# A change to a kernel

A Trainium2 kernel in raw Bass. Each change is traced through the code before it is run; then its result is given, and at the end why.

## The inputs

The reference program's inputs, by name, type and shape:

~~~text
x: float32 [4, 256, 256]
ctx_1024: float32 [4, 256, 128]
g_xattn: float32 [1]
g_ffn: float32 [1]
L0_xattn_Wq: float32 [128, 128]
L0_xattn_bq: float32 [128]
L0_xattn_Wk: float32 [128, 128]
L0_xattn_bk: float32 [128]
L0_ffn_gate_w: float32 [64, 256]
L0_ffn_mask_up_w: float32 [8, 256, 8]
L0_ffn_gate_proj_w: float32 [8, 176, 256]
L0_ffn_up_proj_w: float32 [8, 176, 256]
L0_ffn_down_proj_w: float32 [8, 256, 176]
L0_ffn_inv_map: int32 [8, 8]
~~~

## The kernel

This version passes the check below. Parts that the changes do not touch are left out, as marked.

~~~python
from contextlib import ExitStack
import numpy as np
import concourse.bass as bass
from concourse import mybir
ALU = mybir.AluOpType
ACT = mybir.ActivationFunctionType
AX = mybir.AxisListType
F32 = mybir.dt.float32
F16 = mybir.dt.float16
I32 = mybir.dt.int32
P = 128
B, L, D = 4, 256, 256
C = 128
E, G, GS, INNER = 64, 8, 8, 176
T = B * L // P
TB = L // P
KD = D // P
CH = 512
NCH = B * L // CH
TC = CH // P
BC = CH // L
GI = G * INNER
NJ = GI // P
SG = 5
COPY = SG * GS
BASE = (0, G - SG)
SPLIT = 6
SC_SCALE = 256.0
EPS = 1e-5
TINY = 2.0 ** -40
EDGE = SPLIT * P
# ... lines 32 to 40 left out
K_ID, K_NEG, K_IOTA, K_END = 0, P, P + 1, P + 2
# ... lines 42 to 52 left out
def block_kernel(nc, ctxT, x, wqkT, bqk, gates, gateT, upT, downT, maskgwT, inv_map, consts, ind, out):
    with ExitStack() as ctx:
        def sb(name, shape, dt=F32):
            return ctx.enter_context(nc.sbuf_tensor(name, shape, dt))
        def sem(name):
            return ctx.enter_context(nc.semaphore(name))
        ctx_sb = sb("ctx_sb", [P, B * L])
        wqk_sb, bqk_sb = sb("wqk_sb", [P, 2, C]), sb("bqk_sb", [P, 2])
        gates_sb, tg = sb("gates_sb", [P, 2]), sb("tg", [P, 2])
        cst = sb("cst", [P, K_END])
        x_sb = sb("x_sb", [P, T, D])
        w_all = sb("w_all", [P, 2 * KD * GI])
        w32 = [w_all[:, w * KD * GI:(w + 1) * KD * GI].rearrange("p (k j) -> p k j", k=KD) for w in range(2)]
        w_hi = [sb("gate_hi", [P, KD, GI], F16), sb("up_hi", [P, KD, GI], F16)]
        w_lo = [sb("gate_lo", [P, KD, GI], F16), sb("up_lo", [P, KD, GI], F16)]
        down32 = sb("down32", [P, NJ, D])
        down_hl = sb("down_hl", [P, NJ, 2, D], F16)
        mg32 = sb("mg32", [P, KD, 2 * E])
# ... lines 71 to 76 left out
        inv_i, inv_f, inv_n = sb("inv_i", [E, E], I32), sb("inv_f", [E, E]), sb("inv_n", [E, E])
        onehot = sb("onehot", [E, E])
        id16 = sb("id16", [P, P], F16)
        ind32, ind16 = sb("ind32", [2 * G, GI]), sb("ind16", [P, GI], F16)
        qT, kT = sb("qT", [P, B * L]), sb("kT", [P, B * L])
        xh1 = sb("xh1", [P, T, D])
        stats, mv = sb("stats", [P, TC, 6]), sb("mv", [P, T, 2])
        stats2, mv2 = sb("stats2", [P, TC, 6]), sb("mv2", [P, T, 2])
        half = sb("half", [P, TC])
        var1, rstd1 = sb("var1", [P, T]), sb("rstd1", [P, T])
        var2, rstd2 = sb("var2", [P, T]), sb("rstd2", [P, T])
        rmax, rsum, rinv = sb("rmax", [P, T]), sb("rsum", [P, T]), sb("rinv", [P, T])
        att = sb("att", [P, T, L])
# ... lines 90 to 100 left out
        sck = sb("sck", [P, T, 2 * G], F16)
        stkT = sb("stkT", [P, 2, B * L], F16)
        sckT = sb("sckT", [P, B * L], F16)
        silu, act32 = sb("silu", [P, 2, CH]), sb("act32", [P, 2, CH])
        a_hi = w_all[:, :].bitcast(F16).rearrange("p (c n) -> p c n", c=NJ)
        a_lo = sb("a_lo", [P, NJ, B * L], F16)
        bank = [ctx.enter_context(nc.psum_tensor(f"bank{i}", [P, 512], F32)) for i in range(8)]
        QK = (4, 5)
        ENERGY = (0, 2, 1, 3)
        XH1T = (1, 3, 1, 3)
        MIX = (0, 2, 6, 7)
        ROUTE, ROUTE_T = 6, 7
        GATE, UP, SCAL = (0, 1), (2, 3), (4, 5)
        ld = {n: sem("ld_" + n) for n in ("ctx0", "ctx1", "wqk", "bqk", "gates", "cst", "ind", "x0", "x1", "mg", "inv",
                                           "gate0", "gate1", "up0", "up1", "down")}
        s_mv1, s_mv2, s_rstd2 = sem("mv1_ready"), sem("mv2_ready"), sem("rstd2_ready")
        s_stk0 = sem("stack_ends_cleared")
        s_zero, s_id16, s_ind16 = sem("zeroed"), sem("id16_ready"), sem("ind16_ready")
        s_tg = sem("gates_tanh")
        s_q, s_k, s_qc, s_kc = sem("q_ready"), sem("k_ready"), sem("q_copied"), sem("k_copied")
        s_rstd1, s_xh1 = sem("rstd1_ready"), sem("xh1_ready")
        s_e, s_rmax, s_exp, s_att = sem("energy_ready"), sem("rowmax_ready"), sem("exp_ready"), sem("att_ready")
        s_attT, s_attTc = sem("attT_ready"), sem("attT_copied")
        s_xhT, s_xhTc = sem("xh1T_ready"), sem("xh1T_copied")
        s_xm, s_x1, s_xh2 = sem("xm_ready"), sem("x1_ready"), sem("xh2_ready")
# ... lines 126 to 129 left out
        s_stk, s_stT, s_stTc = sem("stack_ready"), sem("stackT_ready"), sem("stackT_copied")
        s_onehot = sem("onehot_ready")
        s_whi = [sem("gate_hi_ready"), sem("up_hi_ready")]
        s_wlo = [sem("gate_lo_ready"), sem("up_lo_ready")]
        s_dhi, s_dlo = sem("down_hi_ready"), sem("down_lo_ready")
        s_mghi, s_mglo, s_pad = sem("mask_gw_hi_ready"), sem("mask_gw_lo_ready"), sem("pad_ready")
        s_mup, s_muhi, s_mu = sem("mu_psum_ready"), sem("mu_hi_ready"), sem("mu_ready")
# ... lines 137 to 141 left out
        SEG = mu_segments()
        DOWN_PIECES = [(n * NJ // 4, (n + 1) * NJ // 4) for n in range(4)]
        MU_BANK = (4, 5)
        WARM_UP = 8
        ident = cst[:, K_ID:K_ID + P]
        neg_mu = cst[:, K_NEG:K_NEG + 1]
        xv = x.rearrange("b (t p) d -> p (b t) d", p=P)
# ... lines 149 to 151 left out
        block = ctx.enter_context(nc.Block())
        @block.sync
        def _(sp):
            sp.dma_start(wqk_sb[:, :, :], wqkT.rearrange("p (w c) -> p w c", w=2)).then_inc(ld["wqk"], 16)
            sp.dma_start(x_sb[:, 0:TC, :], xv[:, 0:TC, :]).then_inc(ld["x0"], 16)
            sp.dma_start(cst[:, :], consts).then_inc(ld["cst"], 16)
            sp.dma_start(mg32[:, :, :], maskgwT.rearrange("(k p) e -> p k e", p=P)).then_inc(ld["mg"], 16)
            for piece, cols in enumerate((slice(0, EDGE), slice(EDGE, GI))):
                if piece == 1:
                    sp.dma_start(ctx_sb[:, CH:], ctxT[:, CH:]).then_inc(ld["ctx1"], 16)
                    sp.dma_start(x_sb[:, TC:T, :], xv[:, TC:T, :]).then_inc(ld["x1"], 16)
                for w, (name, src) in enumerate((("gate", gateT), ("up", upT))):
                    sp.dma_start(w32[w][:, :, cols], src.rearrange("(k p) j -> p k j", p=P)[:, :, cols]
                                 ).then_inc(ld[f"{name}{piece}"], 16)
            sp.dma_start(down32[:, :, :], downT.rearrange("(c p) d -> p c d", p=P)).then_inc(ld["down"], 16)
            with sp.Fori(0, T) as t:
                sp.wait_ge(s_out, t + 1)
                sp.dma_start(ov[:, bass.ds(t, 1), :], x_sb[:, bass.ds(t, 1), :]).then_inc(s_st, 16)
            sp.wait_ge(s_st, 16 * T)
        @block.tensor
        def _(pe):
# ... lines 173 to 176 left out
            def project(ch):
                n = slice(ch * CH, (ch + 1) * CH)
                pe.matmul(bank[QK[1]][:, :], wqk_sb[:, 1, :], ctx_sb[:, n], start=True, stop=True).then_inc(s_k, 1)
                pe.matmul(bank[QK[0]][:, :], wqk_sb[:, 0, :], ctx_sb[:, n], start=True, stop=True).then_inc(s_q, 1)
            def energy(b):
                for t in range(TB):
                    m = b * L + t * P
                    i = pe.matmul(bank[ENERGY[b]][:, t * L:(t + 1) * L], qT[:, m:m + P], kT[:, b * L:(b + 1) * L],
                                  start=True, stop=True)
                i.then_inc(s_e, 1)
            def transpose_batch(b, src, dst_bank, done):
                for k in range(KD):
                    for t in range(TB):
                        i = pe.transpose(dst_bank[:, k * L + t * P:k * L + (t + 1) * P],
                                         src[:, b * TB + t, k * P:(k + 1) * P], ident)
                i.then_inc(done, 1)
            def xh1_transpose(b):
                pe.wait_ge(s_xh1, TB * (b + 1))
                transpose_batch(b, xh1, bank[XH1T[b]], s_xhT)
            def att_transpose(b):
                pe.wait_ge(s_att, TB * (b + 1))
                transpose_batch(b, att, bank[ENERGY[b]], s_attT)
            def mix(b):
                pe.wait_ge(s_attTc, b + 1)
                pe.wait_ge(s_xhTc, b + 1)
                for t in range(TB):
                    for k in range(KD):
                        i = pe.matmul(bank[MIX[b]][:, t * L:(t + 1) * L], xh1T[:, b % 2, k, t * P:(t + 1) * P],
                                      attT[:, b, k, :], start=(k == 0), stop=(k == KD - 1))
                i.then_inc(s_xm, 1)
            def xh2_transpose(b):
                pe.wait_ge(s_xh2, b + 1)
                transpose_batch(b, xh2, bank[MIX[b]], s_x2T)
            def logits(ch):
                if ch == 0:
                    pe.wait_ge(s_mglo, 1)
                pe.wait_ge(s_x2lo, BC * (ch + 1))
                for t in range(TC):
                    m = slice(ch * CH + t * P, ch * CH + (t + 1) * P)
                    dst = bank[ROUTE][:, t * E:(t + 1) * E]
                    for k in range(KD):
                        pe.matmul(dst, xT_lo[:, k, m], gw_lo[:, k, :], start=(k == 0), stop=False)
                        i = split_mm(dst, xT_hi[:, k, m], xT_lo[:, k, m], gw_hi[:, k, :], gw_lo[:, k, :],
                                     False, k == KD - 1)
                i.then_inc(s_lg, 1)
            def we_transpose(ch):
                pe.wait_ge(s_we, ch + 1)
                for t in range(TC):
                    i = pe.transpose(bank[ROUTE_T][0:E, t * P:(t + 1) * P], we[:, ch * TC + t, :], ident)
                i.then_inc(s_weT, 1)
            def gather(ch):
                if ch == 0:
                    pe.wait_ge(s_onehot, 1)
                pe.wait_ge(s_weTc, ch + 1)
                for t in range(TC):
                    i = pe.matmul(bank[ROUTE][:, t * E:(t + 1) * E],
                                  weT[:, ch * CH + t * P:ch * CH + (t + 1) * P], onehot[:, :],
                                  start=True, stop=True)
                i.then_inc(s_fl, 1)
# ... lines 236 to 246 left out
            def mu_segment(n):
                s, slot, a, z = SEG[n]
                if n == 0:
                    pe.wait_ge(s_pad, 2)
                    pe.wait_ge(s_qc, 2)
                    pe.wait_ge(s_kc, 2)
                if n in (0, SG):
                    for w in range(2):
                        pe.wait_ge(s_wlo[w], 1 + s)
                if n >= 2:
                    pe.wait_ge(s_mu, n - 1)
                for w in range(2):
                    dst = bank[MU_BANK[n % 2]][:, w * INNER:w * INNER + z - a]
                    for k in range(KD):
                        i = split_mm(dst, pad_window(pad_hi, k, s, slot), pad_window(pad_lo, k, s, slot),
                                     w_hi[w][:, k, a:z], w_lo[w][:, k, a:z], k == 0, k == KD - 1)
                i.then_inc(s_mup, 1)
            def tile_x(ch, w, c, par, used):
                if used is not None:
                    pe.wait_ge((s_silu, s_a)[w], used)
                n, col = slice(ch * CH, (ch + 1) * CH), bass.ds(c * P, P)
                for k in range(KD):
                    split_mm(bank[(GATE, UP)[w][par]][:, :], w_hi[w][:, k, col], w_lo[w][:, k, col],
                             xT_hi[:, k, n], xT_lo[:, k, n], k == 0, False)
            def tile_soft(ch, w, c, s, par):
                n, col = slice(ch * CH, (ch + 1) * CH), bass.ds(c * P, P)
                pe.matmul(bank[(GATE, UP)[w][par]][:, :], mu[:, w, col], stkT[:, s, n],
                          start=False, stop=True).then_inc((s_g, s_u)[w], 1)
            def tile_scalar(ch, c, par):
                n, col = slice(ch * CH, (ch + 1) * CH), bass.ds(c * P, P)
                pe.matmul(bank[SCAL[par]][:, :], ind16[:, col], sckT[:, n], start=True, stop=True).then_inc(s_sc, 1)
            def unit(ch, c, s, par, used):
                for w in range(2):
                    tile_x(ch, w, c, par, used)
                    tile_soft(ch, w, c, s, par)
                tile_scalar(ch, c, par)
            pe.wait_ge(s_zero, 1)
            for _ in range(WARM_UP):
                pe.matmul(bank[7][:, :], sckT[:, 0:P], sckT[:, 0:CH], start=True, stop=True)
            pe.wait_ge(ld["wqk"], 16)
            pe.wait_ge(ld["ctx0"], 16)
            project(0)
            pe.wait_ge(s_kc, 1)
            pe.wait_ge(s_qc, 1)
            energy(0)
            energy(1)
            pe.wait_ge(ld["cst"], 16)
            xh1_transpose(0)
            xh1_transpose(1)
            pe.wait_ge(ld["ctx1"], 16)
            project(1)
            att_transpose(0)
            att_transpose(1)
            mix(0)
            mix(1)
            pe.wait_ge(s_kc, 2)
            pe.wait_ge(s_qc, 2)
            energy(2)
            energy(3)
            mu_segment(0)
            xh2_transpose(0)
            xh2_transpose(1)
            mu_segment(1)
            logits(0)
            tile_x(0, 0, 0, 0, None)
            tile_x(0, 1, 0, 0, None)
            pe.wait_ge(s_exp, 3 * TB)
            xh1_transpose(2)
            we_transpose(0)
            pe.wait_ge(s_exp, 4 * TB)
            xh1_transpose(3)
            mu_segment(2)
            gather(0)
            mu_segment(3)
            mu_segment(4)
            pe.wait_ge(s_xhTc, 3)
# ... lines 323 to 374 left out
            with pe.Fori(1, TC // 2) as i:
                for h in range(2):
                    down_tile(2 * i + h, h, 2 * i + h - 1)
            pe.wait_ge(s_ahi, NCH * NJ)
            pe.wait_ge(s_alo, NCH * NJ)
            with pe.Fori(TC // 2, T // 2) as i:
                for h in range(2):
                    down_tile(2 * i + h, h, 2 * i + h - 1)
        @block.scalar
        def _(act):
            act.dma_start(ctx_sb[:, 0:CH], ctxT[:, 0:CH]).then_inc(ld["ctx0"], 16)
            act.dma_start(bqk_sb[:, :], bqk).then_inc(ld["bqk"], 16)
            act.dma_start(gates_sb[:, :], gates.partition_broadcast(P)).then_inc(ld["gates"], 16)
            act.dma_start(inv_i[:, :], inv_map.partition_broadcast(E)).then_inc(ld["inv"], 16)
            act.dma_start(ind32[:, :], ind).then_inc(ld["ind"], 16)
            def q_copy(ch):
                act.wait_ge(s_q, ch + 1)
                act.activation(qT[:, ch * CH:(ch + 1) * CH], bank[QK[0]][:, :], ACT.Identity,
                               bias=bqk_sb[:, 0:1]).then_inc(s_qc, 1)
            def exps(b):
                act.wait_ge(s_rmax, b + 1)
                for t in range(b * TB, (b + 1) * TB):
                    act.activation(att[:, t, :], bank[ENERGY[b]][:, (t % TB) * L:(t % TB + 1) * L], ACT.Exp,
                                   bias=rmax[:, t:t + 1], accum_out=rsum[:, t:t + 1]).then_inc(s_exp, 1)
            def attT_copy(b):
                act.wait_ge(s_attT, b + 1)
                act.copy(attT[:, b, :, :].rearrange("p k m -> p (k m)"), bank[ENERGY[b]][:, :]).then_inc(s_attTc, 1)
            def xh1T_copy(b):
                act.wait_ge(s_xhT, b + 1)
                if b >= 2:
                    act.wait_ge(s_xm, b - 1)
                act.copy(xh1T[:, b % 2, :, :].rearrange("p k n -> p (k n)"), bank[XH1T[b]][:, :]
                         ).then_inc(s_xhTc, 1)
            def x2_hi(b):
                act.wait_ge(s_x2T, b + 1)
                act.copy(xT_hi[:, :, b * L:(b + 1) * L],
                         bank[MIX[b]][:, :].rearrange("p (k n) -> p k n", k=KD)).then_inc(s_x2hi, 1)
            def logit_exps(ch):
                act.wait_ge(s_lmax, ch + 1)
                for t in range(TC):
                    n = ch * TC + t
                    act.activation(score[:, n, :], bank[ROUTE][:, t * E:(t + 1) * E], ACT.Exp,
                                   bias=lmax[:, n:n + 1], accum_out=lsum[:, n:n + 1]).then_inc(s_lexp, 1)
            def weT_copy(ch):
                act.wait_ge(s_weT, ch + 1)
                act.copy(weT[:, ch * CH:(ch + 1) * CH], bank[ROUTE_T][0:E, :]).then_inc(s_weTc, 1)
            def flat_exp(ch):
                act.wait_ge(s_fl, ch + 1)
                act.activation(fexp[:, ch * TC:(ch + 1) * TC, :].rearrange("p t e -> p (t e)"),
                               bank[ROUTE][:, 0:TC * E], ACT.Exp).then_inc(s_fexp, 1)
# ... lines 425 to 432 left out
            def weight_hi(w, piece):
                act.wait_ge(ld[f"{('gate', 'up')[w]}{piece}"], 16)
                cols = (slice(0, EDGE), slice(EDGE, GI))[piece]
                act.copy(w_hi[w][:, :, cols], w32[w][:, :, cols]).then_inc(s_whi[w], 1)
# ... lines 437 to 439 left out
            def mu_high(n):
                s, slot, a, z = SEG[n]
                act.wait_ge(s_mup, n + 1)
                if n >= 2:
                    act.wait_ge(s_mu, n - 1)
                act.copy(mu_hi[:, n % 2, :, 0:z - a],
                         bank[MU_BANK[n % 2]][:, 0:2 * INNER].rearrange("p (w j) -> p w j", w=2)[:, :, 0:z - a]
                         ).then_inc(s_muhi, 1)
            def activate(n, c, par, tok, used):
# ... lines 449 to 451 left out
                act.activation(silu[:, par, :], bank[GATE[par]][:, :], ACT.Silu).then_inc(s_silu, 1)
                act.wait_ge(s_a, n + 1)
                act.copy(a_hi[:, c, tok], act32[:, par, :]).then_inc(s_ahi, 1)
            act.wait_ge(ld["gates"], 16)
            act.activation(tg[:, :], gates_sb[:, :], ACT.Tanh).then_inc(s_tg, 1)
            act.wait_ge(ld["bqk"], 16)
            q_copy(0)
            act.wait_ge(ld["mg"], 16)
            act.copy(mg_hi[:, :, :], mg32[:, :, :]).then_inc(s_mghi, 1)
            exps(0)
            exps(1)
            xh1T_copy(0)
            xh1T_copy(1)
            attT_copy(0)
            attT_copy(1)
            weight_hi(0, 0)
            q_copy(1)
            weight_hi(1, 0)
            exps(2)
            exps(3)
            mu_high(0)
            x2_hi(0)
            x2_hi(1)
            weight_hi(0, 1)
            mu_high(1)
            logit_exps(0)
            act.wait_ge(ld["cst"], 16)
            act.copy(id16[:, :], ident).then_inc(s_id16, 1)
            xh1T_copy(2)
            weT_copy(0)
            xh1T_copy(3)
            mu_high(2)
            flat_exp(0)
            mu_high(3)
            weight_hi(1, 1)
            mu_high(4)
            attT_copy(2)
            attT_copy(3)
            act.wait_ge(ld["ind"], 16)
            act.wait_ge(s_zero, 2)
            act.copy(ind16[0:2 * G, :], ind32[:, :]).then_inc(s_ind16, 1)
            mu_high(5)
            mu_high(6)
            stack_copy(0)
            mu_high(7)
            mu_high(8)
            for c in range(NJ):
# ... lines 499 to 506 left out
                if c < len(DOWN_PIECES):
                    if c == 0:
                        act.wait_ge(ld["down"], 16)
                    down_hi(c)
            tok1 = slice(CH, 2 * CH)
# ... lines 512 to 517 left out
        def _(pool):
            def clear(tile):
                return pool.memset(tile.bitcast(F32) if tile.dtype == F16 else tile, 0.0)
            def reciprocal_root(var, rstd, src, ch, ready, done):
                r = slice(ch * TC, (ch + 1) * TC)
                pool.wait_ge(ready, ch + 1)
                step(pool.tensor_scalar(var[:, r], src[:, r, 1], EPS, None, ALU.add))
                pool.tensor_tensor(rstd[:, r], var[:, r], half[:, :], ALU.pow).then_inc(done, 1)
            steps = [0]
            def step(instruction):
                steps[0] += 1
                instruction.then_inc(pool_step, 1)
                pool.wait_ge(pool_step, steps[0])
            def weight_lo(w, piece):
                pool.wait_ge(s_whi[w], piece + 1)
                cols = (slice(0, EDGE), slice(EDGE, GI))[piece]
                pool.tensor_tensor(w_lo[w][:, :, cols], w32[w][:, :, cols], w_hi[w][:, :, cols],
                                   ALU.subtract).then_inc(s_wlo[w], 1)
            def activation_low(n, c, par, tok):
                pool.wait_ge(s_ahi, n + 1)
                pool.tensor_tensor(a_lo[:, c, tok], act32[:, par, :], a_hi[:, c, tok],
                                   ALU.subtract).then_inc(s_alo, 1)
            clear(sckT[:, :]).then_inc(s_zero, 1)
            step(pool.memset(half[:, :], -0.5))
            clear(pad_hi[:, :, :, :].rearrange("p k s w -> p (k s w)"))
            step(clear(pad_lo[:, :, :, :].rearrange("p k s w -> p (k s w)")))
            pool.memset(stk[:, :, :, 3 * COPY:], 0.0).then_inc(s_stk0, 1)
            reciprocal_root(var1, rstd1, mv, 0, s_mv1, s_rstd1)
            pool.wait_ge(s_mghi, 1)
            pool.tensor_tensor(mg_lo[:, :, :], mg32[:, :, :], mg_hi[:, :, :], ALU.subtract).then_inc(s_mglo, 1)
            pool.wait_ge(s_mglo, 1)
            for pad, mask in ((pad_hi, mask_hi), (pad_lo, mask_lo)):
                for s, first in ((0, 0), (1, 1)):
                    for k in range(KD):
                        g0 = BASE[s] + first
                        dst = pad[:, k, s, :].rearrange("p (g w) -> p g w", w=P)[:, first:SG, 0:3 * COPY]
                        dst = dst.rearrange("p g (r c) -> p g r c", r=3)[:, :, :, 0:GS]
                        src = mask[:, k, g0 * GS:(g0 + SG - first) * GS].rearrange("p (g a i) -> p g a i", a=1, i=GS)
                        i = pool.tensor_copy(dst, src.to_broadcast([P, SG - first, 3, GS]))
                i.then_inc(s_pad, 1)
            clear(ind16[:, :]).then_inc(s_zero, 1)
            weight_lo(1, 0)
            reciprocal_root(var2, rstd2, mv2, 0, s_mv2, s_rstd2)
            reciprocal_root(var1, rstd1, mv, 1, s_mv1, s_rstd1)
            weight_lo(1, 1)
            for c in range(NJ):
                if c == 3:
                    reciprocal_root(var2, rstd2, mv2, 1, s_mv2, s_rstd2)
                activation_low(c, c, c % 2, slice(0, CH))
                if 4 <= c < 4 + len(DOWN_PIECES):
                    n = c - 4
                    pool.wait_ge(s_dhi, n + 1)
                    d = slice(*DOWN_PIECES[n])
                    pool.tensor_tensor(down_hl[:, d, 1, :], down32[:, d, :], down_hl[:, d, 0, :],
                                       ALU.subtract).then_inc(s_dlo, 1)
            tok1 = slice(CH, 2 * CH)
            with pool.Fori(0, NJ // 2) as i:
                for h in range(2):
                    activation_low(2 * i + (NJ + h), bass.ds(2 * i + h, 1), (NJ + h) % 2, tok1)
            activation_low(2 * NJ - 1, NJ - 1, (2 * NJ - 1) % 2, tok1)
        @block.vector
        def _(dve):
            steps = [0]
            def step(instruction):
                steps[0] += 1
                instruction.then_inc(dve_step, 1)
                dve.wait_ge(dve_step, steps[0])
            def statistics(mean_var, stat, ch, tiles, done):
                for t in tiles:
                    i = dve.bn_stats(stat[:, t % TC, :], x_sb[:, t, :])
                step(i)
                for t in tiles:
                    i = dve.bn_aggr(mean_var[:, t, :], stat[:, t % TC, :])
                if done is not None:
                    i.then_inc(done, 1)
            def statistics1(ch):
                dve.wait_ge(ld[f"x{ch}"], 16)
                statistics(mv, stats, ch, range(ch * TC, (ch + 1) * TC), s_mv1)
            def normalise1(b):
                dve.wait_ge(s_rstd1, b // BC + 1)
                for t in range(b * TB, (b + 1) * TB):
                    dve.tensor_scalar(xh1[:, t, :], x_sb[:, t, :], mv[:, t, 0:1], rstd1[:, t:t + 1],
                                      ALU.subtract, ALU.mult).then_inc(s_xh1, 1)
            def k_copy(ch):
                dve.wait_ge(s_k, ch + 1)
                dve.tensor_scalar(kT[:, ch * CH:(ch + 1) * CH], bank[QK[1]][:, :], bqk_sb[:, 1:2], None,
                                  ALU.add).then_inc(s_kc, 1)
            def row_max(b):
                dve.wait_ge(s_e, b + 1)
                dve.tensor_reduce(rmax[:, b * TB:(b + 1) * TB],
                                  bank[ENERGY[b]][:, :].rearrange("p (t n) -> p t n", t=TB), AX.X, ALU.max,
                                  negate=True).then_inc(s_rmax, 1)
            def scale_att(b):
                dve.wait_ge(s_exp, (b + 1) * TB)
                step(dve.reciprocal(rinv[:, b * TB:(b + 1) * TB], rsum[:, b * TB:(b + 1) * TB]))
                for t in range(b * TB, (b + 1) * TB):
                    dve.tensor_scalar(att[:, t, :], att[:, t, :], rinv[:, t:t + 1], tg[:, 0:1],
                                      ALU.mult, ALU.mult).then_inc(s_att, 1)
            def residual(b):
                r = slice(b * TB, (b + 1) * TB)
                dve.wait_ge(s_xm, b + 1)
                step(dve.tensor_tensor(x_sb[:, r, :].rearrange("p t d -> p (t d)"), bank[MIX[b]][:, :],
                                       x_sb[:, r, :].rearrange("p t d -> p (t d)"), ALU.add))
                statistics(mv2, stats2, b // BC, range(b * TB, (b + 1) * TB), s_mv2 if b % BC == BC - 1 else None)
            def normalise2(b):
                dve.wait_ge(s_rstd2, b // BC + 1)
                for t in range(b * TB, (b + 1) * TB):
                    i = dve.tensor_scalar(xh2[:, t, :], x_sb[:, t, :], mv2[:, t, 0:1], rstd2[:, t:t + 1],
                                          ALU.subtract, ALU.mult)
                i.then_inc(s_xh2, 1)
            def x2_lo(b):
                dve.wait_ge(s_x2hi, b + 1)
                dve.tensor_tensor(xT_lo[:, :, b * L:(b + 1) * L],
                                  bank[MIX[b]][:, :].rearrange("p (k n) -> p k n", k=KD),
                                  xT_hi[:, :, b * L:(b + 1) * L], ALU.subtract).then_inc(s_x2lo, 1)
            def logit_max(ch):
                dve.wait_ge(s_lg, ch + 1)
                dve.tensor_reduce(lmax[:, ch * TC:(ch + 1) * TC],
                                  bank[ROUTE][:, 0:TC * E].rearrange("p (t e) -> p t e", t=TC), AX.X, ALU.max,
                                  negate=True).then_inc(s_lmax, 1)
# ... lines 638 to 651 left out
            def slot_softmax(ch):
# ... lines 653 to 667 left out
                if ch == 0:
                    dve.wait_ge(s_stk0, 1)
                dve.tensor_scalar(sck[:, r, 0:G], scal[:, r, :], SC_SCALE, None, ALU.mult)
                for s in range(2):
# ... lines 672 to 677 left out
                    dve.tensor_tensor(stk[:, r, s, 2 * COPY:3 * COPY], src, stk[:, r, s, 0:COPY], ALU.subtract)
                dve.scalar_tensor_tensor(sck[:, r, G:2 * G], scal[:, r, :], SC_SCALE, sck[:, r, 0:G],
                                         ALU.mult, ALU.subtract).then_inc(s_stk, 1)
            def weight_lo(w, piece):
                dve.wait_ge(s_whi[w], piece + 1)
                cols = (slice(0, EDGE), slice(EDGE, GI))[piece]
                dve.tensor_tensor(w_lo[w][:, :, cols], w32[w][:, :, cols], w_hi[w][:, :, cols],
                                  ALU.subtract).then_inc(s_wlo[w], 1)
            def mu_stack(n):
                s, slot, a, z = SEG[n]
                dve.wait_ge(s_muhi, n + 1)
                dve.scalar_tensor_tensor(mu[:, :, a:z], mu_hi[:, n % 2, :, 0:z - a], neg_mu,
                                         bank[MU_BANK[n % 2]][:, 0:2 * INNER]
                                         .rearrange("p (w j) -> p w j", w=2)[:, :, 0:z - a],
                                         ALU.mult, ALU.add).then_inc(s_mu, 1)
            def multiply(n, par, low):
                dve.wait_ge(s_silu, n + 1)
# ... lines 695 to 701 left out
                    dve.wait_ge(s_alo, low)
                dve.tensor_tensor(act32[:, par, :], silu[:, par, :], bank[SCAL[par]][:, :], ALU.mult
                                  ).then_inc(s_a, 1)
            dve.wait_ge(ld["bqk"], 16)
            k_copy(0)
            statistics1(0)
            row_max(0)
            normalise1(0)
            row_max(1)
            normalise1(1)
            dve.wait_ge(s_tg, 1)
            scale_att(0)
            scale_att(1)
            k_copy(1)
            dve.wait_ge(ld["inv"], 16)
            step(dve.tensor_copy(inv_f[:, :], inv_i[:, :]))
            step(dve.tensor_scalar(inv_n[:, :], inv_f[:, :], 0.0, float(E), ALU.is_lt, ALU.mult))
            step(dve.tensor_tensor(inv_f[:, :], inv_f[:, :], inv_n[:, :], ALU.add))
            step(dve.tensor_scalar(inv_f[:, :], inv_f[:, :], 0.0, float(E - 1), ALU.max, ALU.min))
            dve.wait_ge(ld["cst"], 16)
            dve.tensor_scalar(onehot[:, :], inv_f[:, :], cst[0:E, K_IOTA:K_IOTA + 1], None,
                              ALU.is_equal).then_inc(s_onehot, 1)
            weight_lo(0, 0)
            statistics1(1)
            residual(0)
            residual(1)
            row_max(2)
            normalise2(0)
            normalise2(1)
            row_max(3)
            mu_stack(0)
            x2_lo(0)
            x2_lo(1)
            normalise1(2)
            normalise1(3)
            logit_max(0)
            mu_stack(1)
            weight_lo(0, 1)
            top_scores(0)
            scale_att(2)
            scale_att(3)
            mu_stack(2)
            mu_stack(3)
            slot_softmax(0)
            for n in range(4, len(SEG)):
                mu_stack(n)
# ... lines 748 to 775 left out
_OUT = ((B, L, D), "float32")
def kernel(x, ctx_1024, g_xattn, g_ffn, L0_xattn_Wq, L0_xattn_bq, L0_xattn_Wk, L0_xattn_bk, L0_ffn_gate_w,
# ... lines 778 to 780 left out
    inv = np.ascontiguousarray(L0_ffn_inv_map).reshape(-1)
    if inv.dtype.itemsize == 8:
        inv = inv.view(np.int32)[::2]
# ... lines 784 to 800 left out
    args = [nc.dram_tensor(k, v.shape, mybir.dt.from_np(v.dtype), kind="ExternalInput").ap()
            for k, v in arrays.items()]
    out = nc.dram_tensor("out", _OUT[0], mybir.dt.from_np(np.dtype(_OUT[1])), kind="ExternalOutput").ap()
# ... lines 804 to 807 left out
~~~

## The check

Each version is built for the chip and then run in the instruction-level simulator with its race detector on. The run must end, and the outputs must be finite and agree with the reference within bounds. A version can fail by a data race, a semaphore race, a deadlock, NaN or inf, wrong values, a read of memory that it has not written, or a refusal by the build. The simulator fills memory that was never written with NaN and refuses most reads of bytes that still belong to an earlier tile. The race detector takes semaphore waits and drains, with what follows from them, as order. Queue order serves between TensorE's matmuls and transposes, except in the row-tile case below; on another engine it does not order a compute instruction's write after an earlier compute instruction's read, whatever the distance. It also counts as data races, when nothing orders them, two engines on one PSUM bank and 32-partition quadrant, reads included; two matmuls from different row tiles of one tiling mode into one bank and quadrant; and two Pool instructions in which different Q7 cores both read or both write the same 16 partitions, the cores being counted from each operand's start partition. A wait on an engine's compute instruction covers its earlier compute instructions. Most reads of SBUF or PSUM bytes last written under another tensor's name are refused, padding included.

## Change 1, to the kernel above

~~~diff
--- before.py
+++ after.py
@@ -101,6 +101,7 @@
         sck = sb("sck", [P, T, 2 * G], F16)
         stkT = sb("stkT", [P, 2, B * L], F16)
         sckT = sb("sckT", [P, B * L], F16)
+        warm = sb("warm", [P, P], F16)
         silu, act32 = sb("silu", [P, 2, CH]), sb("act32", [P, 2, CH])
         a_hi = w_all[:, :].bitcast(F16).rearrange("p (c n) -> p c n", c=NJ)
         a_lo = sb("a_lo", [P, NJ, B * L], F16)
@@ -114,11 +115,11 @@
         ld = {n: sem("ld_" + n) for n in ("ctx0", "ctx1", "wqk", "bqk", "gates", "cst", "ind", "x0", "x1", "mg", "inv",
                                            "gate0", "gate1", "up0", "up1", "down")}
         s_mv1, s_mv2, s_rstd2 = sem("mv1_ready"), sem("mv2_ready"), sem("rstd2_ready")
-        s_stk0 = sem("stack_ends_cleared")
+        s_stk0, s_warm = sem("stack_ends_cleared"), sem("warm_cleared")
         s_zero, s_id16, s_ind16 = sem("zeroed"), sem("id16_ready"), sem("ind16_ready")
         s_tg = sem("gates_tanh")
         s_q, s_k, s_qc, s_kc = sem("q_ready"), sem("k_ready"), sem("q_copied"), sem("k_copied")
-        s_rstd1, s_xh1 = sem("rstd1_ready"), sem("xh1_ready")
+        s_rstd1, s_xh1, s_rinv = sem("rstd1_ready"), sem("xh1_ready"), sem("rinv_ready")
         s_e, s_rmax, s_exp, s_att = sem("energy_ready"), sem("rowmax_ready"), sem("exp_ready"), sem("att_ready")
         s_attT, s_attTc = sem("attT_ready"), sem("attT_copied")
         s_xhT, s_xhTc = sem("xh1T_ready"), sem("xh1T_copied")
@@ -142,7 +143,7 @@
         SEG = mu_segments()
         DOWN_PIECES = [(n * NJ // 4, (n + 1) * NJ // 4) for n in range(4)]
         MU_BANK = (4, 5)
-        WARM_UP = 8
+        WARM_UP = 34
         ident = cst[:, K_ID:K_ID + P]
         neg_mu = cst[:, K_NEG:K_NEG + 1]
         xv = x.rearrange("b (t p) d -> p (b t) d", p=P)
@@ -152,17 +153,24 @@
         block = ctx.enter_context(nc.Block())
         @block.sync
         def _(sp):
+            def weights(w, piece):
+                name, src = (("gate", gateT), ("up", upT))[w]
+                cols = (slice(0, EDGE), slice(EDGE, GI))[piece]
+                sp.dma_start(w32[w][:, :, cols], src.rearrange("(k p) j -> p k j", p=P)[:, :, cols]
+                             ).then_inc(ld[f"{name}{piece}"], 16)
             sp.dma_start(wqk_sb[:, :, :], wqkT.rearrange("p (w c) -> p w c", w=2)).then_inc(ld["wqk"], 16)
             sp.dma_start(x_sb[:, 0:TC, :], xv[:, 0:TC, :]).then_inc(ld["x0"], 16)
+            sp.dma_start(gates_sb[:, :], gates.partition_broadcast(P)).then_inc(ld["gates"], 16)
+            sp.dma_start(mg32[:, :, :], maskgwT.rearrange("(k p) e -> p k e", p=P)).then_inc(ld["mg"], 16)
             sp.dma_start(cst[:, :], consts).then_inc(ld["cst"], 16)
-            sp.dma_start(mg32[:, :, :], maskgwT.rearrange("(k p) e -> p k e", p=P)).then_inc(ld["mg"], 16)
-            for piece, cols in enumerate((slice(0, EDGE), slice(EDGE, GI))):
-                if piece == 1:
-                    sp.dma_start(ctx_sb[:, CH:], ctxT[:, CH:]).then_inc(ld["ctx1"], 16)
-                    sp.dma_start(x_sb[:, TC:T, :], xv[:, TC:T, :]).then_inc(ld["x1"], 16)
-                for w, (name, src) in enumerate((("gate", gateT), ("up", upT))):
-                    sp.dma_start(w32[w][:, :, cols], src.rearrange("(k p) j -> p k j", p=P)[:, :, cols]
-                                 ).then_inc(ld[f"{name}{piece}"], 16)
+            weights(0, 0)
+            sp.dma_start(ctx_sb[:, CH:], ctxT[:, CH:]).then_inc(ld["ctx1"], 16)
+            sp.dma_start(inv_i[:, :], inv_map.partition_broadcast(E)).then_inc(ld["inv"], 16)
+            weights(1, 0)
+            sp.dma_start(x_sb[:, TC:T, :], xv[:, TC:T, :]).then_inc(ld["x1"], 16)
+            weights(0, 1)
+            weights(1, 1)
+            sp.dma_start(ind32[:, :], ind).then_inc(ld["ind"], 16)
             sp.dma_start(down32[:, :, :], downT.rearrange("(c p) d -> p c d", p=P)).then_inc(ld["down"], 16)
             with sp.Fori(0, T) as t:
                 sp.wait_ge(s_out, t + 1)
@@ -252,7 +260,7 @@
                     pe.wait_ge(s_kc, 2)
                 if n in (0, SG):
                     for w in range(2):
-                        pe.wait_ge(s_wlo[w], 1 + s)
+                        pe.wait_ge(s_wlo[w], KD * (1 + s))
                 if n >= 2:
                     pe.wait_ge(s_mu, n - 1)
                 for w in range(2):
@@ -280,9 +288,9 @@
                     tile_x(ch, w, c, par, used)
                     tile_soft(ch, w, c, s, par)
                 tile_scalar(ch, c, par)
-            pe.wait_ge(s_zero, 1)
+            pe.wait_ge(s_warm, 1)
             for _ in range(WARM_UP):
-                pe.matmul(bank[7][:, :], sckT[:, 0:P], sckT[:, 0:CH], start=True, stop=True)
+                pe.matmul(bank[7][:, 0:P], warm[:, :], warm[:, :], start=True, stop=True)
             pe.wait_ge(ld["wqk"], 16)
             pe.wait_ge(ld["ctx0"], 16)
             project(0)
@@ -292,10 +300,10 @@
             energy(1)
             pe.wait_ge(ld["cst"], 16)
             xh1_transpose(0)
-            xh1_transpose(1)
             pe.wait_ge(ld["ctx1"], 16)
             project(1)
             att_transpose(0)
+            xh1_transpose(1)
             att_transpose(1)
             mix(0)
             mix(1)
@@ -303,20 +311,22 @@
             pe.wait_ge(s_qc, 2)
             energy(2)
             energy(3)
-            mu_segment(0)
             xh2_transpose(0)
             xh2_transpose(1)
+            logits(0)
+            pe.wait_ge(s_wlo[0], KD)
+            tile_x(0, 0, 0, 0, None)
+            pe.wait_ge(s_wlo[1], KD)
+            tile_x(0, 1, 0, 0, None)
+            mu_segment(0)
             mu_segment(1)
-            logits(0)
-            tile_x(0, 0, 0, 0, None)
-            tile_x(0, 1, 0, 0, None)
+            we_transpose(0)
             pe.wait_ge(s_exp, 3 * TB)
             xh1_transpose(2)
-            we_transpose(0)
+            mu_segment(2)
+            gather(0)
             pe.wait_ge(s_exp, 4 * TB)
             xh1_transpose(3)
-            mu_segment(2)
-            gather(0)
             mu_segment(3)
             mu_segment(4)
             pe.wait_ge(s_xhTc, 3)
@@ -384,9 +394,6 @@
         def _(act):
             act.dma_start(ctx_sb[:, 0:CH], ctxT[:, 0:CH]).then_inc(ld["ctx0"], 16)
             act.dma_start(bqk_sb[:, :], bqk).then_inc(ld["bqk"], 16)
-            act.dma_start(gates_sb[:, :], gates.partition_broadcast(P)).then_inc(ld["gates"], 16)
-            act.dma_start(inv_i[:, :], inv_map.partition_broadcast(E)).then_inc(ld["inv"], 16)
-            act.dma_start(ind32[:, :], ind).then_inc(ld["ind"], 16)
             def q_copy(ch):
                 act.wait_ge(s_q, ch + 1)
                 act.activation(qT[:, ch * CH:(ch + 1) * CH], bank[QK[0]][:, :], ACT.Identity,
@@ -452,44 +459,45 @@
                 act.activation(silu[:, par, :], bank[GATE[par]][:, :], ACT.Silu).then_inc(s_silu, 1)
                 act.wait_ge(s_a, n + 1)
                 act.copy(a_hi[:, c, tok], act32[:, par, :]).then_inc(s_ahi, 1)
+            act.wait_ge(s_warm, 1)
+            act.activation(tg[:, :], warm[:, 0:2], ACT.Tanh)
+            q_copy(0)
             act.wait_ge(ld["gates"], 16)
             act.activation(tg[:, :], gates_sb[:, :], ACT.Tanh).then_inc(s_tg, 1)
-            act.wait_ge(ld["bqk"], 16)
-            q_copy(0)
             act.wait_ge(ld["mg"], 16)
             act.copy(mg_hi[:, :, :], mg32[:, :, :]).then_inc(s_mghi, 1)
             exps(0)
             exps(1)
             xh1T_copy(0)
+            attT_copy(0)
             xh1T_copy(1)
-            attT_copy(0)
             attT_copy(1)
             weight_hi(0, 0)
             q_copy(1)
             weight_hi(1, 0)
-            exps(2)
-            exps(3)
-            mu_high(0)
+            weight_hi(0, 1)
             x2_hi(0)
             x2_hi(1)
-            weight_hi(0, 1)
-            mu_high(1)
+            exps(2)
+            weight_hi(1, 1)
             logit_exps(0)
+            exps(3)
             act.wait_ge(ld["cst"], 16)
             act.copy(id16[:, :], ident).then_inc(s_id16, 1)
+            mu_high(0)
+            mu_high(1)
+            weT_copy(0)
             xh1T_copy(2)
-            weT_copy(0)
-            xh1T_copy(3)
             mu_high(2)
             flat_exp(0)
+            xh1T_copy(3)
+            act.wait_ge(ld["ind"], 16)
+            act.wait_ge(s_zero, 2)
+            act.copy(ind16[0:2 * G, :], ind32[:, :]).then_inc(s_ind16, 1)
             mu_high(3)
-            weight_hi(1, 1)
             mu_high(4)
             attT_copy(2)
             attT_copy(3)
-            act.wait_ge(ld["ind"], 16)
-            act.wait_ge(s_zero, 2)
-            act.copy(ind16[0:2 * G, :], ind32[:, :]).then_inc(s_ind16, 1)
             mu_high(5)
             mu_high(6)
             stack_copy(0)
@@ -518,21 +526,31 @@
         def _(pool):
             def clear(tile):
                 return pool.memset(tile.bitcast(F32) if tile.dtype == F16 else tile, 0.0)
-            def reciprocal_root(var, rstd, src, ch, ready, done):
-                r = slice(ch * TC, (ch + 1) * TC)
-                pool.wait_ge(ready, ch + 1)
+            def reciprocal_root(var, rstd, src, b, batches, ready, done):
+                r = slice(b * TB, (b + batches) * TB)
+                pool.wait_ge(ready, b + batches)
                 step(pool.tensor_scalar(var[:, r], src[:, r, 1], EPS, None, ALU.add))
-                pool.tensor_tensor(rstd[:, r], var[:, r], half[:, :], ALU.pow).then_inc(done, 1)
+                pool.tensor_tensor(rstd[:, r], var[:, r], half[:, 0:batches * TB], ALU.pow).then_inc(done, batches)
             steps = [0]
             def step(instruction):
                 steps[0] += 1
                 instruction.then_inc(pool_step, 1)
                 pool.wait_ge(pool_step, steps[0])
-            def weight_lo(w, piece):
+            def weight_lo(w, piece, k):
                 pool.wait_ge(s_whi[w], piece + 1)
                 cols = (slice(0, EDGE), slice(EDGE, GI))[piece]
-                pool.tensor_tensor(w_lo[w][:, :, cols], w32[w][:, :, cols], w_hi[w][:, :, cols],
+                pool.tensor_tensor(w_lo[w][:, k, cols], w32[w][:, k, cols], w_hi[w][:, k, cols],
                                    ALU.subtract).then_inc(s_wlo[w], 1)
+            def normalise1(b):
+                pool.wait_ge(s_rstd1, b + 1)
+                for t in range(b * TB, (b + 1) * TB):
+                    pool.tensor_scalar(xh1[:, t, :], x_sb[:, t, :], mv[:, t, 0:1], rstd1[:, t:t + 1],
+                                       ALU.subtract, ALU.mult).then_inc(s_xh1, 1)
+            def scale_att(b):
+                pool.wait_ge(s_rinv, b + 1)
+                for t in range(b * TB, (b + 1) * TB):
+                    pool.tensor_scalar(att[:, t, :], att[:, t, :], rinv[:, t:t + 1], tg[:, 0:1],
+                                       ALU.mult, ALU.mult).then_inc(s_att, 1)
             def activation_low(n, c, par, tok):
                 pool.wait_ge(s_ahi, n + 1)
                 pool.tensor_tensor(a_lo[:, c, tok], act32[:, par, :], a_hi[:, c, tok],
@@ -542,7 +560,8 @@
             clear(pad_hi[:, :, :, :].rearrange("p k s w -> p (k s w)"))
             step(clear(pad_lo[:, :, :, :].rearrange("p k s w -> p (k s w)")))
             pool.memset(stk[:, :, :, 3 * COPY:], 0.0).then_inc(s_stk0, 1)
-            reciprocal_root(var1, rstd1, mv, 0, s_mv1, s_rstd1)
+            reciprocal_root(var1, rstd1, mv, 0, 1, s_mv1, s_rstd1)
+            reciprocal_root(var1, rstd1, mv, 1, 1, s_mv1, s_rstd1)
             pool.wait_ge(s_mghi, 1)
             pool.tensor_tensor(mg_lo[:, :, :], mg32[:, :, :], mg_hi[:, :, :], ALU.subtract).then_inc(s_mglo, 1)
             pool.wait_ge(s_mglo, 1)
@@ -555,14 +574,31 @@
                         src = mask[:, k, g0 * GS:(g0 + SG - first) * GS].rearrange("p (g a i) -> p g a i", a=1, i=GS)
                         i = pool.tensor_copy(dst, src.to_broadcast([P, SG - first, 3, GS]))
                 i.then_inc(s_pad, 1)
+            pool.wait_ge(ld["inv"], 16)
+            step(pool.tensor_copy(inv_f[:, :], inv_i[:, :]))
+            step(pool.tensor_scalar(inv_n[:, :], inv_f[:, :], 0.0, float(E), ALU.is_lt, ALU.mult))
+            step(pool.tensor_tensor(inv_f[:, :], inv_f[:, :], inv_n[:, :], ALU.add))
+            step(pool.tensor_scalar(inv_f[:, :], inv_f[:, :], 0.0, float(E - 1), ALU.max, ALU.min))
+            pool.wait_ge(ld["cst"], 16)
+            pool.tensor_scalar(onehot[:, :], inv_f[:, :], cst[0:E, K_IOTA:K_IOTA + 1], None,
+                               ALU.is_equal).then_inc(s_onehot, 1)
+            weight_lo(0, 0, 0)
+            reciprocal_root(var2, rstd2, mv2, 0, 1, s_mv2, s_rstd2)
+            reciprocal_root(var2, rstd2, mv2, 1, 1, s_mv2, s_rstd2)
+            weight_lo(0, 0, 1)
+            reciprocal_root(var1, rstd1, mv, 2, 2, s_mv1, s_rstd1)
+            weight_lo(0, 1, 0)
+            weight_lo(0, 1, 1)
+            normalise1(2)
+            weight_lo(1, 1, 0)
+            weight_lo(1, 1, 1)
+            normalise1(3)
+            scale_att(2)
+            scale_att(3)
             clear(ind16[:, :]).then_inc(s_zero, 1)
-            weight_lo(1, 0)
-            reciprocal_root(var2, rstd2, mv2, 0, s_mv2, s_rstd2)
-            reciprocal_root(var1, rstd1, mv, 1, s_mv1, s_rstd1)
-            weight_lo(1, 1)
             for c in range(NJ):
-                if c == 3:
-                    reciprocal_root(var2, rstd2, mv2, 1, s_mv2, s_rstd2)
+                if c in (2, 3):
+                    reciprocal_root(var2, rstd2, mv2, c, 1, s_mv2, s_rstd2)
                 activation_low(c, c, c % 2, slice(0, CH))
                 if 4 <= c < 4 + len(DOWN_PIECES):
                     n = c - 4
@@ -582,19 +618,19 @@
                 steps[0] += 1
                 instruction.then_inc(dve_step, 1)
                 dve.wait_ge(dve_step, steps[0])
-            def statistics(mean_var, stat, ch, tiles, done):
+            def statistics(mean_var, stat, b, done):
+                tiles = range(b * TB, (b + 1) * TB)
                 for t in tiles:
                     i = dve.bn_stats(stat[:, t % TC, :], x_sb[:, t, :])
                 step(i)
                 for t in tiles:
                     i = dve.bn_aggr(mean_var[:, t, :], stat[:, t % TC, :])
-                if done is not None:
-                    i.then_inc(done, 1)
-            def statistics1(ch):
-                dve.wait_ge(ld[f"x{ch}"], 16)
-                statistics(mv, stats, ch, range(ch * TC, (ch + 1) * TC), s_mv1)
+                i.then_inc(done, 1)
+            def statistics1(b):
+                dve.wait_ge(ld[f"x{b // BC}"], 16)
+                statistics(mv, stats, b, s_mv1)
             def normalise1(b):
-                dve.wait_ge(s_rstd1, b // BC + 1)
+                dve.wait_ge(s_rstd1, b + 1)
                 for t in range(b * TB, (b + 1) * TB):
                     dve.tensor_scalar(xh1[:, t, :], x_sb[:, t, :], mv[:, t, 0:1], rstd1[:, t:t + 1],
                                       ALU.subtract, ALU.mult).then_inc(s_xh1, 1)
@@ -607,9 +643,12 @@
                 dve.tensor_reduce(rmax[:, b * TB:(b + 1) * TB],
                                   bank[ENERGY[b]][:, :].rearrange("p (t n) -> p t n", t=TB), AX.X, ALU.max,
                                   negate=True).then_inc(s_rmax, 1)
+            def sum_reciprocal(b):
+                dve.wait_ge(s_exp, (b + 1) * TB)
+                dve.reciprocal(rinv[:, b * TB:(b + 1) * TB], rsum[:, b * TB:(b + 1) * TB]).then_inc(s_rinv, 1)
             def scale_att(b):
-                dve.wait_ge(s_exp, (b + 1) * TB)
-                step(dve.reciprocal(rinv[:, b * TB:(b + 1) * TB], rsum[:, b * TB:(b + 1) * TB]))
+                sum_reciprocal(b)
+                dve.wait_ge(s_rinv, b + 1)
                 for t in range(b * TB, (b + 1) * TB):
                     dve.tensor_scalar(att[:, t, :], att[:, t, :], rinv[:, t:t + 1], tg[:, 0:1],
                                       ALU.mult, ALU.mult).then_inc(s_att, 1)
@@ -618,9 +657,9 @@
                 dve.wait_ge(s_xm, b + 1)
                 step(dve.tensor_tensor(x_sb[:, r, :].rearrange("p t d -> p (t d)"), bank[MIX[b]][:, :],
                                        x_sb[:, r, :].rearrange("p t d -> p (t d)"), ALU.add))
-                statistics(mv2, stats2, b // BC, range(b * TB, (b + 1) * TB), s_mv2 if b % BC == BC - 1 else None)
+                statistics(mv2, stats2, b, s_mv2)
             def normalise2(b):
-                dve.wait_ge(s_rstd2, b // BC + 1)
+                dve.wait_ge(s_rstd2, b + 1)
                 for t in range(b * TB, (b + 1) * TB):
                     i = dve.tensor_scalar(xh2[:, t, :], x_sb[:, t, :], mv2[:, t, 0:1], rstd2[:, t:t + 1],
                                           ALU.subtract, ALU.mult)
@@ -678,10 +717,10 @@
                     dve.tensor_tensor(stk[:, r, s, 2 * COPY:3 * COPY], src, stk[:, r, s, 0:COPY], ALU.subtract)
                 dve.scalar_tensor_tensor(sck[:, r, G:2 * G], scal[:, r, :], SC_SCALE, sck[:, r, 0:G],
                                          ALU.mult, ALU.subtract).then_inc(s_stk, 1)
-            def weight_lo(w, piece):
+            def weight_lo(w, piece, k):
                 dve.wait_ge(s_whi[w], piece + 1)
                 cols = (slice(0, EDGE), slice(EDGE, GI))[piece]
-                dve.tensor_tensor(w_lo[w][:, :, cols], w32[w][:, :, cols], w_hi[w][:, :, cols],
+                dve.tensor_tensor(w_lo[w][:, k, cols], w32[w][:, k, cols], w_hi[w][:, k, cols],
                                   ALU.subtract).then_inc(s_wlo[w], 1)
             def mu_stack(n):
                 s, slot, a, z = SEG[n]
@@ -702,46 +741,37 @@
                     dve.wait_ge(s_alo, low)
                 dve.tensor_tensor(act32[:, par, :], silu[:, par, :], bank[SCAL[par]][:, :], ALU.mult
                                   ).then_inc(s_a, 1)
+            dve.memset(warm[:, :].bitcast(F32), 0.0).then_inc(s_warm, 1)
+            statistics1(0)
             dve.wait_ge(ld["bqk"], 16)
             k_copy(0)
-            statistics1(0)
+            statistics1(1)
             row_max(0)
             normalise1(0)
             row_max(1)
-            normalise1(1)
             dve.wait_ge(s_tg, 1)
             scale_att(0)
+            normalise1(1)
             scale_att(1)
             k_copy(1)
-            dve.wait_ge(ld["inv"], 16)
-            step(dve.tensor_copy(inv_f[:, :], inv_i[:, :]))
-            step(dve.tensor_scalar(inv_n[:, :], inv_f[:, :], 0.0, float(E), ALU.is_lt, ALU.mult))
-            step(dve.tensor_tensor(inv_f[:, :], inv_f[:, :], inv_n[:, :], ALU.add))
-            step(dve.tensor_scalar(inv_f[:, :], inv_f[:, :], 0.0, float(E - 1), ALU.max, ALU.min))
-            dve.wait_ge(ld["cst"], 16)
-            dve.tensor_scalar(onehot[:, :], inv_f[:, :], cst[0:E, K_IOTA:K_IOTA + 1], None,
-                              ALU.is_equal).then_inc(s_onehot, 1)
-            weight_lo(0, 0)
-            statistics1(1)
+            statistics1(2)
             residual(0)
             residual(1)
+            normalise2(0)
+            statistics1(3)
+            normalise2(1)
+            x2_lo(0)
             row_max(2)
-            normalise2(0)
-            normalise2(1)
+            x2_lo(1)
+            weight_lo(1, 0, 0)
+            weight_lo(1, 0, 1)
+            logit_max(0)
             row_max(3)
-            mu_stack(0)
-            x2_lo(0)
-            x2_lo(1)
-            normalise1(2)
-            normalise1(3)
-            logit_max(0)
-            mu_stack(1)
-            weight_lo(0, 1)
+            sum_reciprocal(2)
             top_scores(0)
-            scale_att(2)
-            scale_att(3)
-            mu_stack(2)
-            mu_stack(3)
+            sum_reciprocal(3)
+            for n in range(4):
+                mu_stack(n)
             slot_softmax(0)
             for n in range(4, len(SEG)):
                 mu_stack(n)
~~~

### Trace

1. The hunks in order.
 - New `warm` [P,P] F16 (256 bytes per partition); new semaphores `s_warm`, `s_rinv`; `WARM_UP` 8 to 34.
 - SP: loads reordered, and gates, inv and ind now issued here.
 - PE: `mu_segment` waits `KD*(1+s)` on `s_wlo`. Warm-up matmuls read `warm` and write `bank[7][:, 0:P]`. `xh1_transpose(1)`, `logits(0)`, the two `tile_x` calls, `mu_segment(0..2)`, `we_transpose(0)` and `gather(0)` move.
 - ACT: three DMAs leave. A dummy Tanh of `warm` into `tg` is added, `q_copy(0)` moves ahead, `act.wait_ge(ld["bqk"], 16)` is removed, and copies are reordered.
 - Pool: `reciprocal_root` per batch, `weight_lo` per k, new `normalise1`, `scale_att` and the inv/onehot chain.
 - DVE: memset of `warm`, per-batch statistics, `sum_reciprocal`, `weight_lo(1,0,k)`, new order.

2. `warm`. DVE runs `dve.memset(warm[:, :].bitcast(F32), 0.0).then_inc(s_warm, 1)`. PE and ACT both wait `s_warm` 1 before reading. The memset covers 64 fp32 = 128 F16 columns, so the matmul's [128,128] operands and `warm[:, 0:2]` are written under that name. The matmul output of 128 fp32 columns fits bank 7. Closed by the two waits.

3. `sckT` was cleared under `s_zero` 1, and PE no longer waits for it. Does a later reader lack order? ACT waits `s_zero` 2, the clear of `ind16`, before `stack_copy(0)`. Both increments are Pool's, so the wait covers the `sckT` clear as well. The body of `stack_copy` is left out, but its call stands after that wait.

4. ACT start. The new order is `act.wait_ge(s_warm, 1)`, dummy Tanh, `q_copy(0)`, then `act.wait_ge(ld["gates"], 16)`.
 `q_copy` waits `s_q` >= 1 and reads `bias=bqk_sb[:, 0:1]`. Which wait orders that read after the bqk DMA?
 - ACT itself has waited only `s_warm` and `s_q`.
 - `s_q` comes from `project(0)` on PE, which has waited `s_warm` 1, `ld["wqk"]` 16 and `ld["ctx0"]` 16.
 - `s_warm` comes from DVE's first instruction. DVE's `dve.wait_ge(ld["bqk"], 16)` stands after that memset and after `statistics1(0)`, so it does not precede the increment.
 - ctx0 and bqk are both issued by ACT, ctx0 first. The Trainium skill's DMA page states that DMAs on one queue are not ordered in completion and that only the full completion semaphore shows the data has landed. Even a completed ctx0 says nothing of bqk.

 No path leads from the bqk completion to `q_copy(0)`. The DMA write of `bqk_sb` and the ACT read of it are unordered: a data race on SBUF.

5. The correction to look for is another bqk wait on PE. The left-out lines 173 to 176 precede `project`, inside the tensor block. Neighbouring printed lines are helper definitions, and the printed PE body starts at the `s_warm` wait. The printed waits show nothing for bqk, and the only other bqk wait is DVE's, whose `s_kc` increment PE waits after `project(0)` has already been issued. The finding stands.

6. Dummy Tanh and real Tanh both write `tg`. DVE reads only after `s_tg` 1, the real one's increment; that wait covers ACT's earlier instruction too. The readers are closed.

7. `s_wlo` counts. `s_wlo[0]`: Pool (0,0,0), (0,0,1), (0,1,0), (0,1,1) give 1, 2, 3, 4, all Pool. PE waits 2, then 4 at segment 5: consistent.
 `s_wlo[1]`: DVE (1,0,0), (1,0,1), Pool (1,1,0), (1,1,1). Can PE's `pe.wait_ge(s_wlo[1], KD)` be met by Pool's?
 - Pool's (1,1,0) waits `s_whi[1]` >= 2. ACT's `weight_hi(1,1)` follows `exps(2)`, which needs `row_max(2)`.
 - On DVE, `row_max(2)` stands before `x2_lo(1)` and `weight_lo(1,0,0)`.
 - Pool's earlier `s_mv1` 4 wait reaches only `statistics1(3)`, earlier still.

 Pool may therefore raise the count to 2 while DVE has written one k or none. This is a semaphore race as well, met later than `q_copy(0)`.

8. `s_xh1`. DVE gives 4 from `normalise1(0)` and `(1)`, Pool 5 to 8. Pool's `normalise1(2)` follows the `s_mv1` 4 wait, whose increment is in `statistics1(3)`, after DVE's `normalise1(1)`. Closed by that wait. `s_att` is alike: Pool waits `s_rinv` 3, after DVE's `scale_att(1)`.

9. Counts of `s_rstd1`: Pool adds 1, 1, then 2, giving 4. DVE's `normalise1` needs 1 and 2; Pool's needs 3 and 4. `s_rstd2` gets 1, 2 early and 3, 4 at c = 2 and 3, matching `b + 1`. Closed.

10. Banks. `tile_x` writes banks 0 and 2, last read by `x2_lo(0)` and `x2_lo(1)`; `logits(0)` waits `s_x2lo` 2 first. `xh1_transpose(2)` writes bank 1 = `ENERGY[2]` after `s_exp` 6, and `exps(2)` itself followed `row_max(2)`. `xh1_transpose(3)` on bank 3 has `s_exp` 8. `project(1)` on banks 4 and 5 follows `s_kc` 1 and `s_qc` 1. `mu_segment(0)` on bank 4 waits both at 2. Closed by those waits.

11. Deadlock. ACT's wait for `s_zero` 2 needs Pool's `scale_att(3)`, hence `s_rinv` 4 and `s_exp` 8, which ACT gave in `exps(3)` earlier. DVE's `sum_reciprocal(3)` stands after `top_scores(0)`, served by `logit_exps(0)`, also before it on ACT. `mu_segment(2)` needs `mu_stack(0)`, which needs `mu_high(0)`, before `weT_copy(0)` on ACT. No cycle in the printed lines.

12. Weighing. At least two faults stand. The unguarded read of `bqk_sb` in `q_copy(0)` lies in the first instructions of ACT and is unordered on every schedule. The mixed increments of `s_wlo[1]` come much later. The forecast is a data race on `bqk_sb` as the first failure, with a semaphore race as the second candidate.

Verdict before the run: it fails with a data race (chance of passing: 3 in 100).

### Result

The version failed with a data race.

~~~text
RaceCondition: Single-core race (core 0)
READ(bqk_sb) without proper synchronization with prior op WRITE(bqk_sb) that updates ld_bqk to 16, but this READ only waited on ld_bqk >= 0. The prior op is SDMA packets on HWDGE queue of Activation (qActDynamicHW) engines 0,1,2,3,4,5,6,7,8,9,10,11,12,13,14,15 (#1 on engine 0).
Prior Instruction I-1237 : ACT DMACopy out=[dt.float32@bqk_sb_set:[[2, 128], [1, 2]]] in=[dt.float32@in_bqk_set:[[2, 128], [1, 2]]] queue=qActDynamicHW mode=Copy oob_is_err=True cce_op=AluOpType.bypass single_packet=False ant_dge_precooked=True  update:S[ld_bqk]+=16
Current Instruction I-1241 : ACT Activation wait:S[q_ready]>=1 out=[dt.float32@qT_set:[[1024, 128], [1, 512]]] in=[dt.float32@bank4_set:[[512, 128], [1, 512]], dt.float32@bqk_sb_set:[[2, 128], [1, 1]], 1, 0] func=ActivationFunctionType.Identity  update:S[q_copied]++1
~~~

## Why change 1 failed

Another version passed the same check. Against the failing version (the hunks that bear on the fault; 10 others are left out):

~~~diff
--- before.py
+++ after.py
@@ -460,7 +462,8 @@
                 act.wait_ge(s_a, n + 1)
                 act.copy(a_hi[:, c, tok], act32[:, par, :]).then_inc(s_ahi, 1)
             act.wait_ge(s_warm, 1)
-            act.activation(tg[:, :], warm[:, 0:2], ACT.Tanh)
+            act.activation(unused[:, :], warm[:, 0:2], ACT.Tanh)
+            act.wait_ge(ld["bqk"], 16)
             q_copy(0)
             act.wait_ge(ld["gates"], 16)
             act.activation(tg[:, :], gates_sb[:, :], ACT.Tanh).then_inc(s_tg, 1)
~~~

The message names the pair: the write of `bqk_sb` by ACT's own `dma_start(bqk_sb[:, :], bqk)`, I-1237, and the read by `q_copy(0)`, I-1241, whose only wait is `q_ready` >= 1. Change 1 removed `act.wait_ge(ld["bqk"], 16)`, which stood before `q_copy(0)` in the passing kernel and protected the read there. `q_ready` comes from `project(0)`, which PE issues after `s_warm` 1, `ld["wqk"]` 16 and `ld["ctx0"]` 16. DVE increments `s_warm` before its own bqk wait, so nothing on that path has seen `ld_bqk` at 16; hence "only waited on ld_bqk >= 0".

The deciding rule is in the Trainium skill's DMA page: only the full completion semaphore shows that the data has landed, and DMAs on one queue need not complete in order. ctx0, issued earlier on the same queue, says nothing about bqk.

The repair's added `act.wait_ge(ld["bqk"], 16)` cures it; it is real order, not a silencing. The other hunks of that version are not printed here.

A chip could be harmed too: if the bqk DMA finishes late, the bias is stale and `qT` is wrong. The bqk load is small and PE waits for the larger ctx0 load before `project(0)`, so that is probably rare (inferred), but nothing excludes it (not run).

The trace in hindsight. The forecast was right. Step 4 decided it: it traced `s_q` back through PE and DVE and found no bqk wait. Step 7 holds by the printed lines: `row_max(2)` and `statistics1(3)` both stand before `weight_lo(1, 0, 0)` on DVE, so no wait puts DVE's increments of `s_wlo[1]` before Pool's, and none puts Pool's after PE's wait for `KD`. Step 6: "The readers are closed" holds, yet the two `tg` writes were left unjudged; the repair sends the dummy to `unused`. Step 8 holds too: `s_xh1` and `s_att` each take increments from DVE and Pool, but Pool's waits for `s_mv1` 4 and `s_rinv` 3 put DVE's increments first; this was not reached by the run. Steps 3 and 5 rested partly on left-out lines. The result settles only the `bqk_sb` doubt; the `s_wlo[1]` race is not run, and the printed hunk does not show how the passing version treats that semaphore.

To carry over. When an engine's instructions are reordered and a wait on a small load goes away, trace every wait left before the reader back to that load's own completion semaphore; an earlier DMA on the same queue does not stand in for it.
